# A change to a kernel

A Trainium2 kernel in Tile. Each change is traced through the code before it is run; then its result is given, and at the end why.

## The inputs

From the reference program:

~~~python
kernel_name = 'mk_adaln_d1_jaxref_r4_0a29e5'
_drawn_inputs = setup_inputs
def setup_inputs(seed: int=0):
    np.random.seed(seed)
    _w = jnp.asarray
    def _L0_attn_setup():
        import jax, jax.numpy as jnp
        import numpy as np
        B, C, L = (64, 128, 1024)
        key = jax.random.key(seed)
        x = jax.random.normal(key, (B, C, L), dtype=jnp.float32)
        return {'x': x}
    _L0_attn_in = _L0_attn_setup()
    def _L0_ffn_setup():
        import jax, jax.numpy as jnp
        import numpy as np
        D_MODEL = 1024
        D_FF = 2752
        key = jax.random.key(seed)
        k1, k2, k3, k4 = jax.random.split(key, 4)
        x = jax.random.normal(k1, (2, 512, D_MODEL), dtype=jnp.float32)
        W_gate = jax.random.normal(k2, (D_FF, D_MODEL), dtype=jnp.float32) * D_MODEL ** (-0.5)
        W_up = jax.random.normal(k3, (D_FF, D_MODEL), dtype=jnp.float32) * D_MODEL ** (-0.5)
        W_down = jax.random.normal(k4, (D_MODEL, D_FF), dtype=jnp.float32) * D_FF ** (-0.5)
        return {'x': x, 'W_gate': W_gate, 'W_up': W_up, 'W_down': W_down}
    _L0_ffn_in = _L0_ffn_setup()
    _L0_c = _w((lambda *s: np.random.randn(*s).astype(np.float32) * 0.05)(2, 1024))
    _L0_wmod = _w((lambda *s: np.random.randn(*s).astype(np.float32) * 0.05)(1024, 6 * 1024) * 1024 ** (-0.5))
    _d = {'L0_attn_x': _L0_attn_in['x'], 'L0_ffn_W_gate': _L0_ffn_in['W_gate'], 'L0_ffn_W_up': _L0_ffn_in['W_up'], 'L0_ffn_W_down': _L0_ffn_in['W_down'], 'L0_c': _L0_c, 'L0_wmod': _L0_wmod}
    _x0 = _d['L0_attn_x']
    _d['L0_attn_x'] = jax.random.normal(jax.random.fold_in(jax.random.key(seed), 1), (2, 2048, 1024), dtype=_x0.dtype)
    del _x0
    return _d
def setup_inputs(seed=0):
    import zlib
    import numpy as np
    out = dict(_drawn_inputs(seed))
    spreads = {}
    factors = {}
    for name, (base, spread) in spreads.items():
        noise = np.random.default_rng([zlib.crc32(name.encode()), seed]).standard_normal(out[name].shape)
        drawn = base * np.exp(spread * noise) if base else spread * noise
        out[name] = jnp.asarray(drawn.astype(out[name].dtype))
    for name, factor in factors.items():
        out[name] = (out[name] * factor).astype(out[name].dtype)
    return out
~~~

## The kernel

This version passes the check below. Parts that the changes do not touch are left out, as marked.

~~~python
from contextlib import ExitStack
import concourse.bass as bass
import concourse.tile as tile
from concourse import bass_isa, mybir
from concourse._compat import with_exitstack
from concourse.masks import make_identity
F32 = mybir.dt.float32
F16 = mybir.dt.float16
I32 = mybir.dt.int32
AF = mybir.ActivationFunctionType
ALU = mybir.AluOpType
AX = mybir.AxisListType
PSUM = bass.MemoryType.PSUM
DRAM = bass.MemoryType.DRAM
P = 128
D = 1024
KB = D // P
NTOK = 2048
NCH = NTOK // P
FF = 2752
NF = FF // P
FT = FF - NF * P
NP = NF // 2
KD = 20
KH = KD // 2
TU = 256
NU = NTOK // TU
# ... lines 28 to 30 left out
GU_STEPS = (("X", 1), ("Y", 6), ("Z", 5), ("X", 2), ("Y", 7), ("Z", 3), ("Y", 4))
DN_STEPS = (("X", 1), ("Z", 5), ("Y", 6), ("X", 2), ("Y", 7), ("Z", 3), ("Y", 4))
PARTS = ((0, 0), (0, 1), (1, 0))
@with_exitstack
def adaln_kernel(ctx, tc, x, xT, wgp, wg20, wgl, wd, wd20, wd21, wmod, cT, out, nunits=NU):
    nc = tc.nc
    V, S, G, T, Q = nc.vector, nc.scalar, nc.gpsimd, nc.tensor, nc.sync
    const = ctx.enter_context(tc.tile_pool(name="const", bufs=1))
    small = ctx.enter_context(tc.tile_pool(name="small", bufs=2))
    tmp = ctx.enter_context(tc.tile_pool(name="tmp", bufs=2))
    evp = ctx.enter_context(tc.tile_pool(name="evp", bufs=2))
    wp = ctx.enter_context(tc.tile_pool(name="wp", bufs=5))
    dr = ctx.enter_context(tc.tile_pool(name="dr", bufs=1, space=DRAM))
    ps = ctx.enter_context(tc.tile_pool(name="ps", bufs=2, space=PSUM))
    def ct(shape, name, dt=F32):
        return const.tile(shape, dt, tag=name, name=name)
    big = ct([P, 3, KB * 2 * TU], "big")
    hbt = ct([P, 8 * 4 * TU], "hbt")
# ... lines 49 to 56 stand in the diff
    zt = big[:, 2].rearrange("p (k n c) -> p k n c", k=KB, n=2)
    flat = lambda t: t.rearrange("p a b -> p (a b)")
    def xtile(u):
        return big[:, u % 2].rearrange("p (k n c) -> p k n c", k=KB, n=2)
    ident = ct([P, P], "ident")
    make_identity(nc, ident)
    ones = ct([P, P], "ones")
    V.memset(ones, 1.0 / D)
    epst = ct([P, 1], "epst")
    V.memset(epst, EPS)
    def pow2_tail(pe, s, inv):
        r = small.tile([P, 1], F32, tag="p2r", name="p2r")
        V.reciprocal(r, pe)
        V.tensor_single_scalar(s, r, KSC, ALU.mult)
        V.tensor_single_scalar(inv, pe, 1.0 / KSC, ALU.mult)
    def pow2_from_sumsq(col, s, inv):
        a = small.tile([P, 1], F32, tag="p2a", name="p2a")
        G.partition_all_reduce(a, col, P, bass_isa.ReduceOp.max)
        b = small.tile([P, 1], F32, tag="p2b", name="p2b")
        V.tensor_single_scalar(b, a, 1e-30, ALU.max)
        c = small.tile([P, 1], I32, tag="p2c", name="p2c")
        V.tensor_scalar(c, b.bitcast(I32), 1, 0x7F800000, ALU.logical_shift_right, ALU.bitwise_and)
        d = small.tile([P, 1], I32, tag="p2d", name="p2d")
        V.tensor_single_scalar(d, c, 0x20000000, ALU.add)
        pow2_tail(d.bitcast(F32), s, inv)
    def sumsq(src, col):
        n = src.shape[-1] * (src.shape[-2] if src.ndim > 2 else 1)
        j = evp.tile([P, D], BF16, tag="junk", name="junk", bufs=1)
        p = src.shape[0]
        jv = j[0:p, 0:n]
        if src.ndim > 2:
            jv = jv.rearrange("p (a b) -> p a b", a=src.shape[1])
        S.activation(jv, src, AF.Square, accum_out=col)
    def rsqrt(dst, v, shape, pool, tag):
        s = pool.tile(shape, F32, tag=tag, name=tag + "s")
        S.activation(s, v, AF.Sqrt, bias=epst)
        n = shape[-1]
        for o in range(0, n, P):
            V.reciprocal(dst[:, o:min(n, o + P)], s[:, o:min(n, o + P)])
        V.scalar_tensor_tensor(s, v, EPS, dst, ALU.add, ALU.mult)
# ... lines 97 to 104 stand in the diff
    S.activation(csT, csT, AF.Silu)
    nwm = [0]
    def mod_section(j):
        pm = [ps.tile([P, 512], F32, tag="Z", name=f"pm{j}_{h}") for h in range(2)]
        for kk in range(KB // 2):
            o = 4 * (nwm[0] % 5)
            nwm[0] += 1
            wm = H[:, o:o + 4].rearrange("p (k a) n c -> p k (a n c)", k=2)
            Q.dma_start(wm, wmod[2 * kk * P:(2 * kk + 2) * P, j * D:(j + 1) * D].rearrange("(k p) e -> p k e", p=P))
            for i in range(2):
                k = 2 * kk + i
                for h in range(2):
                    T.matmul(pm[h][0:2, :], csT[:, k, :], wm[:, i, h * 512:(h + 1) * 512],
                             start=k == 0, stop=k == KB - 1)
        row = [evp.tile([P, 512], F32, tag="ev", name=f"row{j}_{h}", bufs=3) for h in range(2)]
        for h in range(2):
            S.copy(row[h][0:2], pm[h][0:2, :])
        pt = ps.tile([P, KB, 2], F32, tag="X", name=f"pt{j}")
        for k in range(KB):
            T.transpose(pt[:, k, :], row[k // 4][0:2, (k % 4) * P:(k % 4 + 1) * P], ident[0:2, 0:2])
        m = ct([P, KB, 2], f"mod{j}")
        V.tensor_copy(m, pt)
        return m
    def gate(g):
        sg = small.tile([P, KB, 2], F32, tag="sg", name="sg")
        V.tensor_scalar(sg, g, 0.0, None, ALU.is_ge)
        V.tensor_scalar(sg, sg, 2.0, -1.0, ALU.mult, ALU.add)
        ab = small.tile([P, KB, 2], F32, tag="ab", name="ab")
        V.tensor_scalar(ab.bitcast(I32), g.bitcast(I32), 0x7FFFFFFF, None, ALU.bitwise_and)
        V.tensor_single_scalar(ab, ab, 0.25, ALU.max)
        V.tensor_tensor(g, ab, sg, ALU.mult)
    NG = NCH // 4
    mom0 = ct([P, KB, NG, 6], "mom0")
    s1 = ct([P, KB, NG], "s1")
    z11 = ct([P, KB, NG], "z11")
    z01 = ct([P, KB, NG], "z01")
# ... lines 141 to 143 left out
    mods = {}
    def load_group(g):
        xg = [xnat[2 * (g % 2) + n] for n in range(2)]
        for c in range(0, 4, 2):
            for n in range(2):
                t0 = (4 * g + c) * P
# ... lines 150 to 152 left out
    def stats(g):
        xg = xgs[g]
        tok = small.tile([P, 2, 2, 4], F32, tag="tok", name="tok")
        for c0 in range(0, 4, 2):
# ... lines 157 to 174 left out
            V.tensor_single_scalar(vv[:, 1], sm, 1.0 / D, ALU.mult)
            rg = small.tile([P, 4], F32, tag="rg", name="rg")
            rsqrt(rg, vv.rearrange("p n c -> p (n c)"), [P, 4], small, "rq")
            V.tensor_copy(tok[:, 0, :, cc], rg.rearrange("p (n c) -> p n c", n=2))
            for c in range(c0, c0 + 2):
                for n in range(2):
                    G.tensor_scalar(xg[n][:, c, :], xg[n][:, c, :], tok[:, 1, n, c:c + 1], tok[:, 0, n, c:c + 1],
                                    ALU.add, ALU.mult)
        p16 = ps.tile([P, P], F32, tag="st", name="p16")
        T.transpose(p16[0:16, :], tok.rearrange("p w n c -> p (w n c)"), ident)
        rows = evp.tile([P, 512], F32, tag="ev", name="rows", bufs=3)[0:16, 0:P]
        V.tensor_copy(rows, p16[0:16, :])
        Q.dma_start(stat[g].rearrange("w n (c p) -> (w n c) p", p=P), rows)
    def moments(g):
        xg = xgs[g]
        for k in range(KB):
            pz = [ps.tile([P, 512], F32, tag="XY"[n], name=f"pz{n}") for n in range(2)]
            for n in range(2):
                for c in range(4):
                    T.transpose(pz[n][:, c * P:(c + 1) * P], xg[n][:, c, k * P:(k + 1) * P], ident)
            V.bn_stats(out=mom0[:, k, g, :], in_=pz[0])
            z1 = evp.tile([P, 512], F32, tag="e1", name="z1")
            S.activation(z1, pz[1], AF.Copy, accum_out=s1[:, k, g:g + 1])
# ... lines 198 to 204 stand in the diff
    dgl = dr.tile([P, 2 * KB * P], F16, tag="dgl", name="dgl")
    dwd = {(m, i): dr.tile([P, 2 * KH * P], F16, tag=f"dwd{m}_{i}", name=f"dwd{m}_{i}")
# ... lines 207 to 270 stand in the diff
        Q.dma_start(r1[0:FT], wd21)
# ... lines 272 to 284 stand in the diff
        gb = mod_section(5)
        gate(gb)
        b1 = ct([P, KB, 2], "b1")
        V.tensor_single_scalar(b1, cb, 1.0, ALU.add)
        mx = small.tile([P, 2], F32, tag="mx", name="mx")
        V.tensor_reduce(mx[:, 0:1], b1.rearrange("p k n -> p (k n)"), AX.X, ALU.max, apply_absolute_value=True)
        V.tensor_reduce(mx[:, 1:2], sb.rearrange("p k n -> p (k n)"), AX.X, ALU.max, apply_absolute_value=True)
        V.scalar_tensor_tensor(mx[:, 0:1], mx[:, 0:1], 33.0, mx[:, 1:2], ALU.mult, ALU.add)
        ma = small.tile([P, 1], F32, tag="ma", name="ma")
        G.partition_all_reduce(ma, mx[:, 0:1], P, bass_isa.ReduceOp.max)
        V.tensor_single_scalar(ma, ma, 1e-15, ALU.max)
        pe = small.tile([P, 1], F32, tag="mpe", name="mpe")
        V.tensor_scalar(pe.bitcast(I32), ma.bitcast(I32), 0x7F800000, None, ALU.bitwise_and)
        sh = ct([P, 1], "sh")
        inv_h = ct([P, 1], "inv_h")
        pow2_tail(pe, sh, inv_h)
# ... lines 301 to 308 stand in the diff
        Q.dma_start(bct, stat[u // 2][:, :, u % 2 * TU:(u % 2 + 1) * TU].partition_broadcast(P))
        E = G if u else V
        nb = [bct[:, i].rearrange("p n c -> p (n c)").unsqueeze(1).broadcast_to([P, 2, 2 * TU]) for i in range(2)]
        f3 = lambda t: t.rearrange("p k n c -> p k (n c)")
        zf, xf = f3(z), f3(xt)
        for q in range(0, KB, 2):
            k = slice(q, q + 2)
            V.tensor_tensor(zf[:, k], xf[:, k], nb[1], ALU.add)
            V.tensor_tensor(zf[:, k], zf[:, k], nb[0], ALU.mult)
            yield
        new_acc = lambda: tmp.tile([P, 2 * TU], F32, tag="acc", name="acc", bufs=1)
        def total(acc):
            pm = ps.tile([P, 2 * TU], F32, tag="st", name="pst")
            T.matmul(pm, ones, acc, start=True, stop=True)
            return pm
        acc = new_acc()
# ... lines 325 to 332 stand in the diff
            yield
        pm = total(acc)
        mean = tmp.tile([P, 2 * TU], F32, tag="r2", name="mean")
        S.copy(mean, pm)
        yield
        acc = new_acc()
        for q in range(KB):
            V.tensor_tensor(zf[:, q], xf[:, q], mean, ALU.subtract)
            if q == 0:
                S.activation(acc, zf[:, q], AF.Square)
            else:
                sq = tmp.tile([P, 2 * TU], F32, tag="o", name="sq", bufs=3)
                S.activation(sq, zf[:, q], AF.Square)
                E.tensor_tensor(acc, acc, sq, ALU.add)
            if q % 2:
                yield
        pv = total(acc)
        r2 = tmp.tile([P, 2 * TU], F32, tag="r2", name="r2")
        rsqrt(r2, pv, [P, 2 * TU], tmp, "r2")
        yield
        r2 = r2.rearrange("p (n c) -> p n c", n=2)
        for n in range(2):
            for q in range(KB):
# ... lines 356 to 358 left out
                if q % 2:
                    yield
    def right_gu():
        b11, b12, b21, b22 = (zt[:, 4 * i:4 * i + 4, n] for i in range(2) for n in range(2))
        def op(i, src):
            S.copy(hb[:, i, 0], src)
            V.tensor_tensor(hb[:, i, 1], src, hb[:, i, 0], ALU.subtract)
        op(1, b11)
        V.tensor_tensor(b11, b12, b11, ALU.subtract)
        yield
        op(5, b11)
        V.tensor_tensor(b11, b22, b11, ALU.subtract)
        yield
        op(6, b11)
        op(2, b21)
        yield
        V.tensor_tensor(b21, b21, b11, ALU.subtract)
        op(0, b12)
        V.tensor_tensor(b12, b22, b12, ALU.subtract)
        yield
        op(7, b12)
        op(3, b22)
# ... lines 381 to 389 stand in the diff
        nf = min(2, NF - 2 * p)
        acc = {a: ps.tile([P, 2, TU], F32, tag=a, name=f"p{a}") for a in "XYZ"}
        pt = {a: acc[a][:, 0:nf] for a in "XYZ"}
        inv = inv_f[:, p:p + 1]
        et = lambda tag, **kw: evp.tile([P, 2, TU], F32, tag=tag, name=tag, **kw)[:, 0:nf]
        seen = set()
        for si, (a, i) in enumerate(GU_STEPS):
            w = ws(i).rearrange("p (h f k c) -> p h f k c", h=2, f=nf, k=4)
            for f in range(nf):
                for k in range(4):
                    for j, (wa, ha) in enumerate(PARTS):
                        T.matmul(pt[a][:, f], w[:, wa, f, k], hb[:, i, ha, k], start=a not in seen,
                                 stop=k == 3 and j == 2, skip_group_check=True)
                        seen.add(a)
            if si == 0:
                e1 = et("e1")
                S.copy(e1, pt["X"])
            if si == 1:
                u2 = et("ev", bufs=3)
                V.tensor_tensor(u2, pt["Y"], e1, ALU.add)
            if si == 2:
                e5 = et("e5", bufs=1)
                S.copy(e5, pt["Z"])
            if si == 3:
                sl = et("sil")
                S.activation(sl, pt["X"], AF.Silu, scale=inv)
            if si == 4:
                c22 = et("ev", bufs=3)
                V.tensor_tensor(c22, pt["Y"], e1, ALU.add)
                V.tensor_tensor(c22, c22, e5, ALU.add)
            if si == 5:
                V.tensor_tensor(u2, pt["Z"], u2, ALU.add)
                sr = et("sil")
                S.activation(sr, u2, AF.Silu, scale=inv)
                V.scalar_tensor_tensor(H[:, 2 * p:2 * p + nf, 1], c22, inv, sr, ALU.mult, ALU.mult)
            if si == 6:
                c21 = et("ev", bufs=3)
                V.tensor_tensor(c21, pt["Y"], e1, ALU.add)
# ... lines 428 to 441 stand in the diff
        up = evp.tile([P, 2, TU], F32, tag="ev", name="up", bufs=3)
        S.activation(sl[0:FT], pl[0:FT], AF.Silu, scale=inv[0:FT])
        S.activation(up[0:FT], pl[FT:P], AF.Copy, scale=inv[FT:P])
        V.memset(asq[:, NP + 1:NP + 2], 0.0)
        V.tensor_tensor(H[0:FT, NF], up[0:FT], sl[0:FT], ALU.mult)
        sumsq(H[0:FT, NF].rearrange("p n c -> p (n c)"), asq[0:FT, NP + 1:NP + 2])
    def unit(u, side, nxt):
        xt = xtile(u)
        asq = small.tile([P, NP + 2], F32, tag="asq", name="asq")
        sc = [small.tile([P, 1], F32, tag=f"sA{i}", name=f"sA{i}") for i in range(2)]
        iv = [small.tile([P, 1], F32, tag=f"iA{i}", name=f"iA{i}") for i in range(2)]
        def close_scale(i, lo, hi):
            c = small.tile([P, 1], F32, tag="cm", name="cm")
            V.tensor_reduce(c, asq[:, lo:hi], AX.X, ALU.max)
            pow2_from_sumsq(c, sc[i], iv[i])
        hq = {(i, n): H[:, KH * i:KH * (i + 1), n] for i in range(2) for n in range(2)}
        b11, b12, b21, b22 = hq[0, 0], hq[0, 1], hq[1, 0], hq[1, 1]
        CH = ((0, 4), (4, 7), (7, 10))
        def right_dn(si):
            i = DN_STEPS[si][1]
            dst = rot16[:, si % 2]
            for lo, hi in CH:
                c = lambda t: t[:, lo:hi]
                if i == 5:
                    G.tensor_tensor(c(b11), c(b12), c(b11), ALU.subtract)
                if i == 6:
                    G.tensor_tensor(c(b11), c(b22), c(b11), ALU.subtract)
                if i == 7:
                    G.tensor_tensor(c(b12), c(b22), c(b12), ALU.subtract)
                if i == 4:
# ... lines 472 to 499 stand in the diff
                    w = wtile(n, f"w{p}_{i}")
                    Q.dma_start(w, dgu[p, i])
                    return w
# ... lines 503 to 521 stand in the diff
                V.tensor_scalar(gbw[:, m], mods["gb"][:, m], inv_wd[:, m % 4:m % 4 + 1], None, ALU.mult)
            V.tensor_scalar(gbt, mods["gb"], inv_wd[:, 4:5], None, ALU.mult)
        cA = small.tile([P, KB, 2], F32, tag="cA", name="cA")
        cB = small.tile([P, KB, 2], F32, tag="cB", name="cB")
        V.tensor_scalar(cA, gbw, iv[0], None, ALU.mult)
        V.tensor_scalar(cB, gbt, iv[1], None, ALU.mult)
        acc = {(a, h): ps.tile([P, 2, TU], F32, tag=a, name=f"d{a}{h}") for a in "XYZ" for h in range(2)}
        def add_to(a, h, j, m, n):
            V.scalar_tensor_tensor(xt[:, m, n], acc[a, h][:, j], cA[:, m, n:n + 1], xt[:, m, n], ALU.mult, ALU.add)
        TO = {0: ("12", "21", "22"), 1: ("22",), 2: ("12",), 3: ("11",), 4: ("22",), 5: ("12",), 6: ("21",)}
        seen = set()
        for si, (a, i) in enumerate(DN_STEPS):
            if si + 1 < 7:
                right_dn(si + 1)
            else:
                for f in range(2):
                    n = FT if f else P
                    split(hp[0:n, f, 0], hp[0:n, f, 1], H[0:n, KD + f].rearrange("p n c -> p (n c)"), sc[1][0:n])
            for mm in range(4):
# ... lines 541 to 550 stand in the diff
                for to in TO[si]:
                    for j in range(2):
                        add_to(a, h, j, 2 * h + j + 4 * (to[0] == "2"), int(to[1] == "2"))
            if nxt is not None:
                if si < 4:
                    for _ in range(4):
                        run_gen(side)
                if si == 3:
                    for _ in side:
                        pass
                if si >= 4:
                    run_gen(nxt)
                    run_gen(nxt)
        for m in range(KB):
            pB = ps.tile([P, 2 * TU], F32, tag="XZ"[m % 2], name="pB")
# ... lines 566 to 596 stand in the diff
    stats(0)
    g0 = prep(0)
    stats(1)
    moments(0)
    load_group(2)
    mods[1] = mod_section(1)
    stats(2)
    moments(1)
    load_group(3)
    stats(3)
    moments(2)
    for _ in range(4):
# ... lines 609 to 675 stand in the diff
    A = np.ascontiguousarray
    x = A(L0_attn_x)
    n = NF * P
    gate = np.asarray(L0_ffn_W_gate)
    up = np.asarray(L0_ffn_W_up)
    down = np.asarray(L0_ffn_W_down)
    wm = np.stack([w[:n].reshape(NF, P, 2, 4, P).transpose(0, 4, 2, 3, 1) for w in (gate, up)], axis=2)
    wgp = A(wm[:2 * NP].reshape(NP, 2, P, 4, 4 * P).transpose(0, 2, 3, 1, 4).reshape(NP, P, 4, 8 * P))
    wg20 = A(wm[2 * NP].reshape(P, 4, 4 * P))
    wgl = A(np.concatenate([w[n:].reshape(FT, KB, P).transpose(2, 1, 0) for w in (gate, up)], axis=2).reshape(P, D))
    dT = down.T
    d6 = dT[:KD * P].reshape(2, KH, P, 2, 4, P).transpose(4, 2, 3, 0, 1, 5)
    return dict(
        x=x,
        xT=A(x.reshape(2, NU, TU, KB, P).transpose(1, 4, 3, 0, 2).reshape(NU, P, KB * 2 * TU)),
        wgp=wgp,
        wg20=wg20,
        wgl=wgl,
        wd=A(d6.reshape(4, P, 4, KH * P)),
        wd20=A(dT[KD * P:n].reshape(P, D)),
        wd21=A(dT[n:].reshape(FT, D)),
# ... lines 697 to 715 left out
~~~

## The check

Each version is built for the chip and then run in the instruction-level simulator with its race detector on. The run must end, and the outputs must be finite and agree with the reference within bounds. A version can fail by a data race, a semaphore race, a deadlock, NaN or inf, wrong values, a read of memory that it has not written, or a refusal by the build. The simulator fills memory that was never written with NaN and refuses most reads of bytes that still belong to an earlier tile. Tile gives a tile its slot at its first write; tiles of one tag take their slots in the order in which the code first writes them, while other ready work may be reordered; a deadlock over slots is found when the kernel is built. The race detector takes semaphore waits and drains, with what follows from them, as order. Queue order serves between TensorE's matmuls and transposes, except in the row-tile case below; on another engine it does not order a compute instruction's write after an earlier compute instruction's read, whatever the distance. It also counts as data races, when nothing orders them, two engines on one PSUM bank and 32-partition quadrant, reads included; two matmuls from different row tiles of one tiling mode into one bank and quadrant; and two Pool instructions in which different Q7 cores both read or both write the same 16 partitions, the cores being counted from each operand's start partition. A wait on an engine's compute instruction covers its earlier compute instructions. Most reads of SBUF or PSUM bytes last written under another tensor's name are refused, padding included.

## Change 1, to the kernel above

~~~diff
--- before.py
+++ after.py
@@ -49,8 +49,7 @@
     H = ct([P, NF + 1, 2, TU], "H")
     rot = ct([P, 2 * KH * TU], "rot")
     hp = ct([P, 2, 2, 2 * TU], "hp", F16)
-    wt20 = ct([P, 2, KB, P], "wt20", F16)
-    wt21 = ct([P, 2, KB, P], "wt21", F16)
+    wt = ct([P, 2, 2, KB, P], "wt", F16)
     bct = ct([P, 2, 2, TU], "bct")
     hb = hbt.bitcast(F16).rearrange("p (o h k c) -> p o h k c", o=8, h=2, k=4)
     rot16 = rot.bitcast(F16).rearrange("p (s h k c) -> p s h k c", s=2, h=2, k=KH)
@@ -97,8 +96,11 @@
         V.tensor_tensor(s, s, dst, ALU.mult)
         V.tensor_scalar(s, s, -0.5, 1.5, ALU.mult, ALU.add)
         V.tensor_tensor(dst, dst, s, ALU.mult)
-    def split(dst_hi, dst_lo, src, s):
-        S.activation(dst_hi, src, AF.Copy, scale=s)
+    def split(dst_hi, dst_lo, src, s, on_pool=False):
+        if on_pool:
+            G.tensor_scalar(dst_hi, src, s, 0.0, ALU.mult, ALU.add)
+        else:
+            S.activation(dst_hi, src, AF.Copy, scale=s)
         V.scalar_tensor_tensor(dst_lo, src, s, dst_hi, ALU.mult, ALU.subtract)
     csT = ct([P, KB, 2], "csT")
     Q.dma_start(csT, cT)
@@ -198,7 +200,10 @@
             sumsq(z1, z11[:, k, g:g + 1])
             pr = evp.tile([P, 512], F32, tag="sil", name="pr")
             V.tensor_tensor_reduce(pr, pz[0], z1, 1.0, 0.0, ALU.mult, ALU.add, accum_out=z01[:, k, g:g + 1])
+    s_gu = ct([P, NP + 2], "s_gu")
+    s_wd = ct([P, 1], "s_wd")
     inv_gu = ct([P, NP + 2], "inv_gu")
+    inv_f = ct([P, NP + 2], "inv_f")
     inv_wd = ct([P, 5], "inv_wd")
     dgu = {(p, i): dr.tile([P, 2 * min(2, NF - 2 * p) * 4 * P], F16, tag=f"dgu{p}_{i}", name=f"dgu{p}_{i}")
            for p in range(NP + 1) for i in range(1, 8)}
@@ -207,64 +212,78 @@
            for m in range(4) for i in range(1, 8)}
     def wtile(n, name):
         return wp.tile([P, 2 * KH * P], F16, tag="w", name=name)[:, 0:n]
-    hpf = hp.rearrange("p a b c -> p (a b c)").bitcast(F32)
-    class Left:
-        def __init__(self, q, s2, n, dst, inv, keep):
-            self.q, self.s2, self.n, self.dst, self.inv, self.keep = q, s2, n, dst, inv, keep
-            self.s = small.tile([P, 1], F32, tag="sw" + keep, name="sw")
-            self.w = {}
-        def load(self, src):
-            for i in range(4):
-                Q.dma_start(self.q[i], src[:, i])
-        def scale(self):
-            c = 1 if self.n <= D else 2
-            sq = small.tile([P, 4 * c], F32, tag="sqw" + self.keep, name="sqw")
-            n = self.n // c
-            for i in range(4 * c):
-                sumsq(self.q[i // c][:, i % c * n:(i % c + 1) * n], sq[:, i:i + 1])
-            c = small.tile([P, 1], F32, tag="sqc", name="sqc")
-            V.tensor_reduce(c, sq, AX.X, ALU.max)
-            pow2_from_sumsq(c, self.s, self.inv)
-        def build(self, i):
-            a11, a12, a21, a22 = self.q
-            if i == 6:
-                G.tensor_tensor(a21, a11, a21, ALU.subtract)
-                G.tensor_tensor(self.s2, a22, a21, ALU.subtract)
-            if i == 5:
-                G.tensor_tensor(a11, self.s2, a11, ALU.add)
-            if i == 3:
-                G.tensor_tensor(a12, a12, self.s2, ALU.subtract)
-            src = {1: a11, 2: a12, 3: a12, 4: a22, 5: a11, 6: self.s2, 7: a21}[i]
-            w = wtile(2 * self.n, "w0")
-            split(w[:, 0:self.n], w[:, self.n:], src, self.s)
-            Q.dma_start(self.dst(i), w)
-            return w
-    ORDER = [i for _, i in GU_STEPS]
-    def left_gu(p):
-        n = min(2, NF - 2 * p) * 4 * P
-        base = big[:, 1 + p % 2]
-        q = [base[:, i * D:i * D + n] for i in range(4)]
-        s2 = (hpf if p % 2 == 0 else H[:, 20:22].rearrange("p a b c -> p (a b c)"))[:, 0:n]
-        L = Left(q, s2, n, lambda i: dgu[p, i], inv_gu[:, p:p + 1], "g")
-        return L
     def gu_src(p):
         return wgp[p] if p < NP else wg20
-    def left_wd(m):
+    ORDER = [i for _, i in GU_STEPS]
+    PLAIN = {1: 0, 2: 1, 4: 3}
+    AHEAD0, AHEAD1 = 3, 4
+    def scale_of(sq, s, inv):
+        c = small.tile([P, 1], F32, tag="sqc", name="sqc")
+        V.tensor_reduce(c, sq, AX.X, ALU.max)
+        pow2_from_sumsq(c, s, inv)
+    def combine(q, i):
+        a11, a12, a21, a22 = q
+        if i == 6:
+            G.tensor_tensor(a21, a11, a21, ALU.subtract)
+            G.tensor_tensor(a22, a22, a21, ALU.subtract)
+        if i == 5:
+            G.tensor_tensor(a11, a22, a11, ALU.add)
+        if i == 3:
+            G.tensor_tensor(a12, a12, a22, ALU.subtract)
+        return {3: a12, 5: a11, 6: a22, 7: a21}[i]
+    class Pair:
+        def __init__(self, p, base):
+            self.p, self.n = p, min(2, NF - 2 * p) * 4 * P
+            self.q = [base[:, i * D:i * D + self.n] for i in range(4)]
+            self.s = s_gu[:, p:p + 1]
+            self.sq = small.tile([P, 4], F32, tag="sqp", name="sqp", bufs=3)
+            self.w = {}
+        def load(self):
+            for i in range(4):
+                Q.dma_start(self.q[i], gu_src(self.p)[:, i])
+        def sums(self, i):
+            sumsq(self.q[i], self.sq[:, i:i + 1])
+        def scale(self):
+            scale_of(self.sq, self.s, inv_gu[:, self.p:self.p + 1])
+            V.tensor_scalar(inv_f[:, self.p:self.p + 1], inv_gu[:, self.p:self.p + 1], mods["inv_h"], None, ALU.mult)
+        def block(self, i):
+            w = self.w[i] = wtile(2 * self.n, "wq")
+            split(w[:, 0:self.n], w[:, self.n:], self.q[i], self.s, on_pool=i % 2 == 1)
+            if i != 2:
+                Q.dma_start(dgu[self.p, (1, 2, 0, 4)[i]], w)
+        def operand(self, i):
+            w = self.w[i] = wtile(2 * self.n, "wo")
+            if i in PLAIN:
+                Q.dma_start(w, dgu[self.p, i])
+            else:
+                split(w[:, 0:self.n], w[:, self.n:], combine(self.q, i), self.s)
+                Q.dma_start(dgu[self.p, i], w)
+    def prep_wd():
         n = KH * P
+        h = n // 2
         q = [rot[:, i * n:(i + 1) * n] for i in range(4)]
-        return Left(q, q[3], n, lambda i: dwd[m, i], inv_wd[:, m:m + 1], "d")
-    def prep_left_over():
-        r = big[:, 1 + (NP + 1) % 2, 0:D]
-        Q.dma_start(r, wgl)
-        w = wtile(2 * D, "wl0")
-        sq = small.tile([P, 1], F32, tag="sq1", name="sq1")
-        sumsq(r, sq)
-        s = small.tile([P, 1], F32, tag="swl", name="swl")
-        pow2_from_sumsq(sq, s, inv_gu[:, NP + 1:NP + 2])
-        split(w[:, 0:D], w[:, D:], r, s)
-        Q.dma_start(dgl, w)
-        return w
-    def prep_wd_tail():
+        wf = wt.rearrange("p a b c d -> p (a b c d)")
+        place = [wf[:, i * n:(i + 1) * n] for i in range(3)] + [hp.rearrange("p a b c -> p (a b c)")[:, 0:n]]
+        nh = 0
+        for m in range(4):
+            for i in range(4):
+                Q.dma_start(q[i], wd[m][:, i])
+            yield
+            sq = small.tile([P, 8], F32, tag="sqd", name="sqd")
+            for i in range(4):
+                for g in range(2):
+                    sumsq(q[i][:, g * h:(g + 1) * h], sq[:, 2 * i + g:2 * i + g + 1])
+                if i % 2:
+                    yield
+            scale_of(sq, s_wd, inv_wd[:, m:m + 1])
+            for i in (4, 1, 2, 6, 5, 7, 3):
+                src = q[PLAIN[i]] if i in PLAIN else combine(q, i)
+                for g in range(2):
+                    w = place[nh % 4]
+                    nh += 1
+                    split(w[:, 0:h], w[:, h:n], src[:, g * h:(g + 1) * h], s_wd)
+                    Q.dma_start(dwd[m, i][:, g * n:(g + 1) * n], w)
+                yield
         r, r1 = rot[:, 0:D], rot[:, D:2 * D]
         V.memset(r1, 0.0)
         Q.dma_start(r, wd20)
@@ -272,13 +291,23 @@
         sq = small.tile([P, 2], F32, tag="sqt", name="sqt")
         for i, rr in enumerate((r, r1)):
             sumsq(rr, sq[:, i:i + 1])
-        q = small.tile([P, 1], F32, tag="sq1", name="sq1")
-        V.tensor_tensor(q, sq[:, 0:1], sq[:, 1:2], ALU.max)
-        s = small.tile([P, 1], F32, tag="swl", name="swt")
-        pow2_from_sumsq(q, s, inv_wd[:, 4:5])
-        for rr, ww in ((r, wt20), (r1, wt21)):
-            ww = ww.rearrange("p h m c -> p h (m c)")
-            split(ww[:, 0], ww[:, 1], rr, s)
+        scale_of(sq, s_wd, inv_wd[:, 4:5])
+        for i, rr in enumerate((r, r1)):
+            ww = wt[:, i].rearrange("p h m c -> p h (m c)")
+            split(ww[:, 0], ww[:, 1], rr, s_wd)
+        yield
+    def prep_left_over():
+        r = zt.rearrange("p k n c -> p (k n c)")[:, 0:D]
+        Q.dma_start(r, wgl)
+        w = wtile(2 * D, "wl0")
+        sq = small.tile([P, 1], F32, tag="sq1", name="sq1")
+        sumsq(r, sq)
+        s = small.tile([P, 1], F32, tag="swl", name="swl")
+        pow2_from_sumsq(sq, s, inv_gu[:, NP + 1:NP + 2])
+        V.tensor_scalar(inv_f[:, NP + 1:NP + 2], inv_gu[:, NP + 1:NP + 2], mods["inv_h"], None, ALU.mult)
+        split(w[:, 0:D], w[:, D:], r, s)
+        Q.dma_start(dgl, w)
+        return w
     def mod_b():
         sb = mod_section(3)
         cb = mod_section(4)
@@ -301,8 +330,8 @@
         V.tensor_scalar(b1, b1, sh, None, ALU.mult)
         V.tensor_scalar(sb, sb, sh, None, ALU.mult)
         mods.update(b1=b1, sb=sb, gb=gb, inv_h=inv_h)
-    alpha = ct([P, KB, 2, 2], "alpha")
-    beta = ct([P, KB, 2], "beta")
+    alpha = ct([P, 2, 2, KB], "alpha")
+    beta = ct([P, 2, KB], "beta")
     def prep(u):
         xt, z = xtile(u), zt
         Q.dma_start(xt.rearrange("p k n c -> p (k n c)"), xT[u])
@@ -325,8 +354,8 @@
         for q in range(KB):
             o = tmp.tile([P, 2, TU], F32, tag="o", name="o", bufs=3)
             for n in range(2):
-                S.activation(o[:, n], z[:, q, 0], AF.Identity, scale=alpha[:, q, n, 0:1], bias=beta[:, q, n:n + 1])
-                V.scalar_tensor_tensor(o[:, n], z[:, q, 1], alpha[:, q, n, 1:2], o[:, n], ALU.mult, ALU.add)
+                S.activation(o[:, n], z[:, q, 0], AF.Identity, scale=alpha[:, n, 0, q:q + 1], bias=beta[:, n, q:q + 1])
+                V.scalar_tensor_tensor(o[:, n], z[:, q, 1], alpha[:, n, 1, q:q + 1], o[:, n], ALU.mult, ALU.add)
             E.tensor_tensor(xt[:, q], xt[:, q], o, ALU.add)
             if q:
                 E.tensor_tensor(acc, xf[:, 0] if q == 1 else acc, xf[:, q], ALU.add)
@@ -381,9 +410,38 @@
         yield
         op(4, b21)
         yield
+    hb0 = hbt[:, 0:KB * 2 * TU].bitcast(F16).rearrange("p (h k c) -> p h k c", h=2, k=KB)
+    def right_gu_plain():
+        zf = zt.rearrange("p k n c -> p k (n c)")
+        for k in range(0, KB, 2):
+            kk = slice(k, k + 2)
+            S.copy(hb0[:, 0, kk], zf[:, kk])
+            V.tensor_tensor(hb0[:, 1, kk], zf[:, kk], hb0[:, 0, kk], ALU.subtract)
+    def gu_plain(p, tick, asq):
+        nf = min(2, NF - 2 * p)
+        inv = inv_f[:, p:p + 1]
+        pt = {(m, f): ps.tile([P, 2, TU], F32, tag="XYZ"[(4 * p + 2 * m + f) % 3], name=f"g{m}{f}")
+              for m in range(2) for f in range(nf)}
+        for i in range(4):
+            m, kh = i // 2, i % 2
+            w = pairs[p].w.pop(i).rearrange("p (h f k c) -> p h f k c", h=2, f=nf, k=4)
+            for f in range(nf):
+                for k in range(4):
+                    for j, (wa, ha) in enumerate(PARTS):
+                        T.matmul(pt[m, f].rearrange("p n c -> p (n c)"), w[:, wa, f, k], hb0[:, ha, 4 * kh + k],
+                                 start=kh == 0 and k == 0 and j == 0, stop=kh == 1 and k == 3 and j == 2)
+            if kh:
+                for f in range(nf):
+                    if m == 0:
+                        sil = evp.tile([P, 2, TU], F32, tag="ev", name="silp", bufs=3)
+                        S.activation(sil, pt[m, f], AF.Silu, scale=inv)
+                        pt["s", f] = sil
+                    else:
+                        V.scalar_tensor_tensor(H[:, 2 * p + f], pt[m, f], inv, pt["s", f], ALU.mult, ALU.mult)
+            tick(i)
+        sumsq(H[:, 2 * p:2 * p + nf].rearrange("p f n c -> p (f n c)"), asq[:, p:p + 1])
     def run_gen(g):
         return next(g, 0) != 0
-    inv_f = ct([P, NP + 2], "inv_f")
     gbw = ct([P, KB, 2], "gbw")
     gbt = ct([P, KB, 2], "gbt")
     def gu_pair(u, p, ws, asq, tick):
@@ -428,14 +486,15 @@
                 V.scalar_tensor_tensor(H[:, 2 * p:2 * p + nf, 0], c21, inv, sl, ALU.mult, ALU.mult)
             tick(si)
         sumsq(H[:, 2 * p:2 * p + nf].rearrange("p f n c -> p (f n c)"), asq[:, p:p + 1])
-    def gu_left_over(w, asq):
+    def gu_left_over(u, w, asq):
         pl = ps.tile([P, 2, TU], F32, tag="X", name="pl")
         w = w.rearrange("p (h k c) -> p h k c", h=2, k=KB)
-        for n in range(2):
+        for n in range(2 if u else 1):
             for k in range(KB):
                 o = ((1, 0), (2, 3))[k // 4][n]
                 for j, (wa, ha) in enumerate(PARTS):
-                    T.matmul(pl[:, n], w[:, wa, k], hb[:, o, ha, k % 4], start=n == 0 and k == 0 and j == 0,
+                    T.matmul(pl[:, n] if u else pl.rearrange("p n c -> p (n c)"), w[:, wa, k],
+                             hb[:, o, ha, k % 4] if u else hb0[:, ha, k], start=n == 0 and k == 0 and j == 0,
                              stop=k == KB - 1 and j == 2, skip_group_check=True)
         inv = inv_f[:, NP + 1:NP + 2]
         sl = evp.tile([P, 2, TU], F32, tag="sil", name="sil")
@@ -472,28 +531,37 @@
                     G.tensor_tensor(c(b21), c(b21), c(b11), ALU.subtract)
                 src = c({1: b11, 5: b11, 6: b11, 2: b21, 7: b12, 3: b22, 4: b21}[i])
                 split(dst[:, 0, lo:hi], dst[:, 1, lo:hi], src, sc[0])
-        if u == 0:
-            wd_gen = wd_prep()
-            over = []
+        wd_gen = prep_wd()
+        over = []
         for p in range(NP + 1):
             if u == 0:
-                V.tensor_scalar(inv_f[:, p:p + 1], inv_gu[:, p:p + 1], mods["inv_h"], None, ALU.mult)
-                cur = lefts[p]
-                def ws(i):
-                    return cur.w.pop(i)
+                def tick(i):
+                    build0(4 * p + i + 1 + AHEAD0)
+                    if p + 2 <= NP and i == 3 - AHEAD0:
+                        pairs[p + 2] = Pair(p + 2, big[:, 1 + p % 2])
+                        pairs[p + 2].load()
+                    if p + 2 <= NP:
+                        if 0 < i < 3:
+                            pairs[p + 2].sums(2 * i - 2)
+                            pairs[p + 2].sums(2 * i - 1)
+                        if i == 3:
+                            pairs[p + 2].scale()
+                    if p:
+                        run_gen(wd_gen)
+                    if p == NP:
+                        if i == 0:
+                            over.append(prep_left_over())
+                        run_gen(side)
+                gu_plain(p, tick, asq)
+            elif u == 1:
                 def tick(si):
-                    if si == 0 and p + 1 <= NP:
-                        lefts[p + 1].scale()
-                    build_next(7 * p + si + 1 + AHEAD)
-                    if si == 7 - 1 - AHEAD and p + 2 <= NP:
-                        lefts[p + 2] = left_gu(p + 2)
-                        lefts[p + 2].load(gu_src(p + 2))
-                    run_gen(wd_gen)
-                    if p == NP:
-                        if si == 0:
-                            over.append(prep_left_over())
-                        if si >= 7 - 1 - AHEAD:
-                            run_gen(side)
+                    build1(7 * p + si + 1 + AHEAD1)
+                    if si == 5 - AHEAD1 and p + 2 <= NP:
+                        pairs[p + 2] = Pair(p + 2, rot if p % 2 == 0 else big[:, 2])
+                        pairs[p + 2].load()
+                    if p >= 9:
+                        run_gen(side)
+                gu_pair(u, p, pairs[p].w.pop, asq, tick)
             else:
                 def ws(i):
                     n = 2 * min(2, NF - 2 * p) * 4 * P
@@ -503,19 +571,18 @@
                 def tick(si):
                     if si % 3 == 0:
                         run_gen(side)
-            gu_pair(u, p, ws, asq, tick)
+                gu_pair(u, p, ws, asq, tick)
             if p == NP - 1:
                 close_scale(0, 0, NP)
         if u == 0:
             for _ in wd_gen:
                 pass
             w = over[0]
-            V.tensor_scalar(inv_f[:, NP + 1:NP + 2], inv_gu[:, NP + 1:NP + 2], mods["inv_h"], None, ALU.mult)
         else:
             w = wtile(2 * D, "wl")
             Q.dma_start(w, dgl)
         right_dn(0)
-        gu_left_over(w, asq)
+        gu_left_over(u, w, asq)
         close_scale(1, NP, NP + 2)
         if u == 0:
             for m in range(KB):
@@ -541,10 +608,10 @@
                 h, j = mm // 2, mm % 2
                 w = wtile(2 * KH * P, f"wd{i}_{mm}")
                 Q.dma_start(w, dwd[mm, i])
-                w = w.rearrange("p (h k c) -> p h k c", h=2, k=KH)
+                w = w.rearrange("p (g h k c) -> p g h k c", g=2, h=2, k=KH // 2)
                 for k in range(KH):
                     for jj, (wa, ha) in enumerate(PARTS):
-                        T.matmul(acc[a, h][:, j], w[:, wa, k], rot16[:, si % 2, ha, k], start=(a, h) not in seen,
+                        T.matmul(acc[a, h][:, j], w[:, k // 5, wa, k % 5], rot16[:, si % 2, ha, k], start=(a, h) not in seen,
                                  stop=k == KH - 1 and jj == 2, skip_group_check=True)
                         seen.add((a, h))
             for h in range(2):
@@ -566,31 +633,19 @@
             for i in range(6):
                 k, (wa, ha) = i // 3, PARTS[i % 3]
                 n = FT if k else P
-                T.matmul(pB, (wt20, wt21)[k][0:n, wa, m, :], hp[0:n, k, ha, :], start=i == 0, stop=i == 5)
+                T.matmul(pB, wt[0:n, k, wa, m, :], hp[0:n, k, ha, :], start=i == 0, stop=i == 5)
             for n in range(2):
                 V.scalar_tensor_tensor(xt[:, m, n], pB[:, n * TU:(n + 1) * TU], cB[:, m, n:n + 1], xt[:, m, n],
                                        ALU.mult, ALU.add)
             if m % 2:
                 Q.dma_start(out[u][:, m - 1:m + 1], xt[:, m - 1:m + 1].rearrange("p m n c -> p m (n c)"))
-    def build_next(g):
-        p, si = g // 7, g % 7
-        if p <= NP:
-            lefts[p].w[ORDER[si]] = lefts[p].build(ORDER[si])
-    def wd_prep():
-        for m in range(4):
-            L = left_wd(m)
-            L.load(wd[m])
-            yield
-            L.scale()
-            yield
-            for i in (4, 1, 2, 6, 5, 7, 3):
-                L.build(i)
-                yield
-                yield
-        prep_wd_tail()
-        yield
-    AHEAD = 3
-    lefts = {0: left_gu(0)}
+    def build0(g):
+        if g // 4 <= NP:
+            pairs[g // 4].block(g % 4)
+    def build1(g):
+        if g // 7 <= NP:
+            pairs[g // 7].operand(ORDER[g % 7])
+    pairs = {0: Pair(0, big[:, 1])}
     mods[0] = mod_section(0)
     load_group(0)
     load_group(1)
@@ -609,67 +664,78 @@
         next(g0)
     moments(3)
     mods[2] = mod_section(2)
-    lefts[0].load(gu_src(0))
-    lefts[0].scale()
+    pairs[0].load()
+    for i in range(4):
+        pairs[0].sums(i)
     sa, ca, ga = mods[0], mods[1], mods[2]
-    S0 = ct([P, KB], "S0")
-    S1 = ct([P, KB], "S1")
-    Z = {(i, j): ct([P, KB], f"Z{i}{j}") for i, j in ((0, 0), (0, 1), (1, 1))}
+    nk = lambda t: t.rearrange("p k n -> p n k")
+    bn = lambda t: nk(t).unsqueeze(2).broadcast_to([P, 2, 2, KB])
+    bm = lambda t: nk(t).unsqueeze(1).broadcast_to([P, 2, 2, KB])
+    four = lambda name: ct([P, 2, 2, KB], name)
+    a1 = ct([P, KB, 2], "a1")
+    V.tensor_single_scalar(a1, ca, 1.0, ALU.add)
+    gate(ga)
+    aa = four("aa")
+    V.tensor_tensor(aa, bn(a1), bm(a1), ALU.mult)
+    hs = ct([P, KB, 2], "hs")
+    V.tensor_single_scalar(hs, sa, NTOK / 2.0, ALU.mult)
+    eye = four("eye")
+    V.memset(eye, 0.0)
+    for n in range(2):
+        V.memset(eye[:, n, n], 1.0)
+    Sz = ct([P, KB, 2], "Sz")
+    Zz = four("Zz")
     mv0 = ct([P, KB, 2], "mv0")
     for k in range(KB):
         V.bn_aggr(out=mv0[:, k, :], in_=mom0[:, k])
-    V.tensor_single_scalar(S0, mv0[:, :, 0], float(NTOK), ALU.mult)
-    V.tensor_tensor(Z[0, 0], mv0[:, :, 0], mv0[:, :, 0], ALU.mult)
-    V.tensor_tensor(Z[0, 0], Z[0, 0], mv0[:, :, 1], ALU.add)
-    V.tensor_single_scalar(Z[0, 0], Z[0, 0], float(NTOK), ALU.mult)
-    V.tensor_reduce(S1, s1, AX.X, ALU.add)
-    V.tensor_reduce(Z[1, 1], z11, AX.X, ALU.add)
-    V.tensor_reduce(Z[0, 1], z01, AX.X, ALU.add)
-    Sn = (S0, S1)
-    a1 = ct([P, KB, 2], "a1")
-    V.tensor_single_scalar(a1, ca, 1.0, ALU.add)
-    gate(ga)
-    Gm = {}
-    t0 = ct([P, KB], "gt0")
-    t1 = ct([P, KB], "gt1")
-    for i, j in ((0, 0), (0, 1), (1, 1)):
-        g = Gm[i, j] = Gm[j, i] = ct([P, KB], f"G{i}{j}")
-        V.tensor_tensor(g, Z[i, j], a1[:, :, i], ALU.mult)
-        V.tensor_tensor(g, g, a1[:, :, j], ALU.mult)
-        for p, q in ((i, j), (j, i)):
-            V.tensor_tensor(t0, Sn[p], a1[:, :, p], ALU.mult)
-            V.tensor_tensor(t0, t0, sa[:, :, q], ALU.mult)
-            V.tensor_tensor(g, g, t0, ALU.add)
-        V.tensor_tensor(t0, sa[:, :, i], sa[:, :, j], ALU.mult)
-        V.scalar_tensor_tensor(g, t0, float(NTOK), g, ALU.mult, ALU.add)
-    isq = float(NTOK) ** -0.5
-    for n in range(2):
-        e = [ct([P, KB], f"e{n}{m}") for m in range(2)]
-        V.tensor_tensor(t0, Gm[n, 0], Gm[n, 1], ALU.max)
-        for m in range(2):
-            V.tensor_tensor(e[m], Gm[n, m], t0, ALU.subtract)
-            S.activation(e[m], e[m], AF.Exp, scale=isq)
-        V.tensor_tensor(t1, e[0], e[1], ALU.add)
-        V.reciprocal(t1, t1)
-        for m in range(2):
-            V.tensor_tensor(e[m], e[m], t1, ALU.mult)
-            if m == n:
-                V.tensor_single_scalar(e[m], e[m], 1.0, ALU.add)
-            V.tensor_tensor(e[m], e[m], ga[:, :, n], ALU.mult)
-            V.tensor_tensor(alpha[:, :, n, m], e[m], a1[:, :, m], ALU.mult)
-            V.tensor_tensor(e[m], e[m], sa[:, :, m], ALU.mult)
-        V.tensor_tensor(beta[:, :, n], e[0], e[1], ALU.add)
+    V.tensor_single_scalar(Sz[:, :, 0], mv0[:, :, 0], float(NTOK), ALU.mult)
+    V.tensor_tensor(Zz[:, 0, 0], mv0[:, :, 0], mv0[:, :, 0], ALU.mult)
+    V.tensor_tensor(Zz[:, 0, 0], Zz[:, 0, 0], mv0[:, :, 1], ALU.add)
+    V.tensor_single_scalar(Zz[:, 0, 0], Zz[:, 0, 0], float(NTOK), ALU.mult)
+    V.tensor_reduce(Sz[:, :, 1], s1, AX.X, ALU.add)
+    V.tensor_reduce(Zz[:, 1, 1], z11, AX.X, ALU.add)
+    V.tensor_reduce(Zz[:, 0, 1], z01, AX.X, ALU.add)
+    V.tensor_copy(Zz[:, 1, 0], Zz[:, 0, 1])
+    V.tensor_tensor(Zz, Zz, aa, ALU.mult)
+    V.tensor_tensor(Sz, Sz, a1, ALU.mult)
+    V.tensor_tensor(Sz, Sz, hs, ALU.add)
+    us = four("us")
+    V.tensor_tensor(us, bn(Sz), bm(sa), ALU.mult)
+    V.tensor_tensor(Zz, Zz, us, ALU.add)
+    V.tensor_tensor(Zz, Zz, us.rearrange("p n m k -> p m n k"), ALU.add)
+    mx = ct([P, 2, KB], "gmx")
+    over_m = lambda t: t.unsqueeze(2).broadcast_to([P, 2, 2, KB])
+    V.tensor_tensor(mx, Zz[:, :, 0], Zz[:, :, 1], ALU.max)
+    V.tensor_tensor(Zz, Zz, over_m(mx), ALU.subtract)
+    S.activation(Zz, Zz, AF.Exp, scale=float(NTOK) ** -0.5)
+    V.tensor_tensor(mx, Zz[:, :, 0], Zz[:, :, 1], ALU.add)
+    V.reciprocal(mx, mx)
+    V.tensor_tensor(Zz, Zz, over_m(mx), ALU.mult)
+    V.tensor_tensor(Zz, Zz, eye, ALU.add)
+    V.tensor_tensor(Zz, Zz, bn(ga), ALU.mult)
+    V.tensor_tensor(alpha, Zz, bm(a1), ALU.mult)
+    V.tensor_tensor(us, Zz, bm(sa), ALU.mult)
+    V.tensor_tensor(beta, us[:, :, 0], us[:, :, 1], ALU.add)
+    pairs[1] = Pair(1, rot)
+    pairs[1].load()
     mod_b()
+    pairs[0].scale()
+    for i in range(AHEAD0 + 1):
+        build0(i)
     for _ in g0:
         pass
-    for i in range(AHEAD + 1):
-        build_next(i)
-    lefts[1] = left_gu(1)
-    for _ in right_gu():
-        pass
-    lefts[1].load(gu_src(1))
+    right_gu_plain()
+    for i in range(4):
+        pairs[1].sums(i)
+    pairs[1].scale()
     for u in range(nunits):
         last = u + 1 == nunits
+        if u == 1:
+            pairs.update({p: Pair(p, big[:, 2] if p else rot) for p in range(2)})
+            for p in range(2):
+                pairs[p].load()
+            for i in range(AHEAD1 + 1):
+                build1(i)
         unit(u, iter(()) if last else prep(u + 1), None if last else right_gu())
 def layouts(L0_attn_x, L0_ffn_W_gate, L0_ffn_W_up, L0_ffn_W_down, L0_c, L0_wmod):
     import numpy as np
~~~

### Trace

**Step 1. Hunks in order.**
- wt20 and wt21 become one `wt` [P,2,2,KB,P] F16, 8192 B per partition as before.
- `split` gains a Pool path for the high part.
- `s_gu` and `s_wd` are new, and `inv_f` moves up.
- `Left` is replaced by `Pair` (tag "sqp", bufs 3), `combine` and `prep_wd` (rot, wt, hp, dwd). The left-over block is staged in zt.
- `alpha` and `beta` are laid out as [n, m, k] and [n, k].
- `hb0`, `right_gu_plain` and `gu_plain` are added: unit 0 uses a plain product on tags X, Y, Z.
- `gu_left_over` takes u.
- Unit 0 calls build0, unit 1 calls build1, and later units read dgu.
- dwd is read as (g h k c).
- The attention coefficients are computed over all n and m at once.

**Step 2. Plain product.** `hb0` takes 4096 fp32 columns of hbt, or 8192 halves, as h=2, k=8, c=512. `right_gu_plain` writes both halves for every k. The host layout gives `q[i]` with i = 2·m + kh, each in (f k c) order. `hb0[:, ha, 4 * kh + k]` matches. Unit 0 therefore gets gate from i=0,1 and up from i=2,3, with `inv` applied to both. This is silu(gate)·up, as required. Each `pt[m, f]` is 512 fp32, one bank. Its first matmul has start (kh=0, k=0, j=0), and its stop comes at kh=1, k=3, j=2. Groups open together sit in separate banks.

**Step 3. Could the PSUM tags deadlock?** For p=0 the tags are X, Y, Z, X. For p=1 they are Y, Z, X, Y. For p=10, with nf=1, they are Y then X. Each tag has two slots, and readers come inside the same pair, with writes in code order. "ev" has 3 slots: two `silp` tiles live until the m=1 multiplies, which precede the next pair's Silu. There is no cycle.

**Step 4. wp slots (5).** Unit 0 builds blocks 0..3, then tick builds 4p+i+4 after block 4p+i has been used, so four are live. At p=10, i=0 nothing more is built and `wl0` joins 41..43. Unit 1 builds 0..4, then tick builds index+5 after index was consumed, so five are live and the fifth waits only for finished matmuls. `prep_wd` takes no wp tile. This fits.

**Step 5. Unit 0 staging.** Pair 0 is in big[:,1] and pair 1 in rot. At p=0, i=0 pair 2 loads into big[:,1]; blocks 0..3 of pair 0 were built before. At p=1, i=0 pair 3 goes to big[:,2] (zt), already copied to hb0. At p=2, i=0 pair 4 overwrites pair 2, whose last block (11) was built at p=1, i=3. Sums run at i=1,2 and scale at i=3; the first block follows at p+1, i=0. rot is needed by `prep_wd` first at p=1, i=0; pair 1's last block, build0(7), was at p=0, i=3. At p=10, prep(1) takes big[:,1] after build0(43). `prep_left_over` uses zt before `run_gen(side)` in that tick. Tile's tracked dependencies order all of these, since they are views of the same tensors.

**Step 6. Unit 1 staging.** Is zt free when pair 1 loads there? `right_gu` has six yields, and steps 4 to 6 of the down pass call it six times, so `op(4, b21)` has been issued. `combine` destroys a22 at i=6, yet 4 is needed later. `PLAIN` closes that, because 1, 2 and 4 come from dgu, written by unit 0's blocks 0, 1 and 3 through `(1, 2, 0, 4)[i]`. Pair 2 loads into rot at p=0, si=1; the last combine (3) of pair 0 was build1(5) at si=0.

At p=9, si=0 the side generator writes zt columns 0..1023, which are pair 9's a11. That tick has just run build1(68), ORDER[5]=3, and only ORDER[6]=4 remains, a DRAM load. No value is lost. Unit 2 then finds 1, 2, 4 from unit 0 and 3, 5, 6, 7 from unit 1.

**Step 7. prep_wd.** n=1280, h=640. The places are wt columns 0..3839 of 4096 and hp columns 0..1279 of 2048. Each DRAM piece is [hi 640 | lo 640] at g·1280. The reader uses `w[:, k // 5, wa, k % 5]`, which agrees. The order (4,1,2,6,5,7,3) reads a22 before it is overwritten. Yields: 10 per m, 40 in all, against 4·10 ticks for p=1..10. The tail runs in the drain loop, before `right_dn(0)` writes rot16. The tail then fills `wt[:, i]` completely, after the staging DMAs have read it, and hp is rewritten only at the last down step.

**Step 8. Attention algebra.** Sz = S·a1 + (N/2)·sa and us[n,m] = Sz_n·sa_m. Adding us and its transpose gives both cross terms and N·sa_n·sa_m once, as before. The maximum and sum run over m; `eye` adds 1 where m=n; `bn(ga)` multiplies by the output row; alpha and beta match the removed formulas. Every entry of Zz is written: [0,0], [1,1], [0,1], and [1,0] by the copy. The readers `alpha[:, n, 0, q:q + 1]` and `beta[:, n, q:q + 1]` match.

**Step 9. Legality.** Are three free dims allowed in `tensor_tensor`? The Trainium skill's page on DVE scalar operands names three 3-D patterns for it, and the SBUF page puts the partition count in a separate field, so they fit. The Pool split reads SBUF and writes SBUF with a [P,1] scalar and an immediate; no PSUM operand reaches it. The low part subtracts the rounded high part actually stored, so rounding on Pool does no harm. `mods["inv_h"]` is first used in `pairs[0].scale()`, after `mod_b()`.

**Step 10. Space.**
- Large constants: 49152+32768+45056+20480+4096+8192+4096+1024 = 164864.
- wp adds 25600, evp 18432 and tmp 12288, giving 221184.
- Printed small tiles come to about 5.5 KB, so the total is near 226700 against 229376 active.
- The printed large tiles alone exceed 208 KiB in the passing kernel too, so the builder's bound must be above that.
- Growth: constants +800 − 448, small tiles +160 − 256, about +256 B.

The tiles of `stats` are left out, so the exact margin stays open, but the growth is slight.

**Step 11. Weighing.** No fault was found. The riskiest new access is the side generator's write into zt at p=9 of unit 1 while pair 9 is unfinished; `if i in PLAIN: Q.dma_start(w, dgu[self.p, i])` closes it. The remaining doubt is SBUF space and the unwritten `sq` tiles of unit 1. The forecast is that the version passes.

Verdict before the run: it passes the check (chance of passing: 84 in 100).

### Result

The version passed the check.

## Why change 1 passed

A near version read memory that it had not written, or went out of bounds:

~~~text
RuntimeError: Attempt to read data for sbuf tensor s_gu_102 (id: 21) accessed memory that's uninitialized
~~~

From that version to this one:

~~~diff
--- before.py
+++ after.py
@@ -541,11 +541,12 @@
                         pairs[p + 2] = Pair(p + 2, big[:, 1 + p % 2])
                         pairs[p + 2].load()
-                    if p + 1 <= NP:
+                    if p + 2 <= NP:
                         if 0 < i < 3:
-                            pairs[p + 1].sums(2 * i - 2)
-                            pairs[p + 1].sums(2 * i - 1)
-                        if i == 2:
-                            pairs[p + 1].scale()
-                    run_gen(wd_gen)
+                            pairs[p + 2].sums(2 * i - 2)
+                            pairs[p + 2].sums(2 * i - 1)
+                        if i == 3:
+                            pairs[p + 2].scale()
+                    if p:
+                        run_gen(wd_gen)
                     if p == NP:
                         if i == 0:
@@ -716,4 +717,6 @@
     V.tensor_tensor(us, Zz, bm(sa), ALU.mult)
     V.tensor_tensor(beta, us[:, :, 0], us[:, :, 1], ALU.add)
+    pairs[1] = Pair(1, rot)
+    pairs[1].load()
     mod_b()
     pairs[0].scale()
@@ -723,6 +726,7 @@
         pass
     right_gu_plain()
-    pairs[1] = Pair(1, big[:, 2])
-    pairs[1].load()
+    for i in range(4):
+        pairs[1].sums(i)
+    pairs[1].scale()
     for u in range(nunits):
         last = u + 1 == nunits
~~~

The easiest place to break was the lead of block building over scaling. `build0(4 * p + i + 1 + AHEAD0)` with `AHEAD0` = 3 gives g = 4p+4 at i = 0. So the first tick of pair p already runs `block(0)` of pair p+1, and `split` reads `s_gu[:, p+1:p+2]` there.

The near version summed `pairs[p + 1]` at i = 1 and 2 and scaled it at i = 2. At p = 0, i = 0, `build0(4)` therefore read `s_gu[:, 1:2]`, which no instruction had written. The message names `s_gu` and "uninitialized"; it names no column, so column 1 is the likely one.

The passing version works on `pairs[p + 2]`, with `scale()` at i = 3. The first block of that pair is g = 4p+8, built at p+1, i = 0. Pair 1 has no such turn, so four `sums` calls and `pairs[1].scale()` precede the unit loop.

That needs pair 1's data early: it is loaded into `rot` before `mod_b()`, while `zt` still serves `g0`. `if p:` then keeps `prep_wd` out of `rot` until `build0(7)` has been issued at p = 0, i = 3.

The rule is that a scale column must be written before the first block reads it. It comes from the code and the message.

On a chip. No chip run of this version is shown, and a pass in the simulator leaves that open.

The trace in hindsight. The forecast was right. Step 5 decided it: "the first block follows at p+1, i=0" closes the near version's fault for pairs 2 to 10. It never says where pair 1 is scaled, though `build0(4)` reads that column in the first tick; `pairs[1].scale()` before the loop closes it. Step 11 ranked the `zt` reuse highest instead.

Step 4 is false in "the fifth waits only for finished matmuls": for the combined blocks 3, 5, 6 and 7, `Q.dma_start(dgu[self.p, i], w)` also reads the slot. That store waits for nothing later, so no cycle follows.

Step 9's pattern-rank argument is an inference from a layout name. Step 10 left the exact margin open, because the `stats` tiles are not printed. The pass settles the space doubt, the operand rank for the build, and the unwritten `sq` tiles of unit 1.

To carry over. When blocks are built a fixed number of steps ahead, compute the step at which each pair's first block reads its scale column and check that the scaling is issued earlier. Check separately the first pairs, which the loop body never scales.
